# A change to a kernel

A Trainium2 kernel in Tile for eight cores. Each change is traced through the code before it is run; then its result is given, and at the end why.

## The inputs

From the reference program:

~~~python
kernel_name = 'mk_sandwich_d1_jaxref_r4_893377'
~~~

The reference program's inputs, by name, type and shape, before any split over the cores:

~~~text
L0_attn_x: bfloat16 [16, 512, 256]
L0_attn_qkv_w: bfloat16 [256, 768]
L0_attn_qkv_b: bfloat16 [768]
L0_attn_rq_w: bfloat16 [256, 64]
L0_attn_rq_b: bfloat16 [64]
L0_attn_rkv_w: bfloat16 [256, 128]
L0_attn_rkv_b: bfloat16 [128]
L0_attn_rout_w: bfloat16 [64, 256]
L0_attn_rout_b: bfloat16 [256]
L0_attn_out_w: bfloat16 [256, 256]
L0_attn_out_b: bfloat16 [256]
L0_attn_gl_w: bfloat16 [16, 1]
L0_attn_gr_w: bfloat16 [16, 1]
L0_ffn_gate_w: bfloat16 [8, 256]
L0_ffn_w_gate: bfloat16 [8, 256, 352]
L0_ffn_w_up: bfloat16 [8, 256, 352]
L0_ffn_w_down: bfloat16 [8, 352, 256]
L0_ffn_sw_gate: bfloat16 [256, 704]
L0_ffn_sw_up: bfloat16 [256, 704]
L0_ffn_sw_down: bfloat16 [704, 256]
~~~

## The kernel

This version passes the check below. Lines that stand in the diff are not repeated here, as marked.

~~~python
import concourse.bass as bass
import concourse.tile as tile
from concourse import mybir
BF = mybir.dt.bfloat16
# ... lines 5 to 10 stand in the diff
NT = 8
EPS = 1e-5
def input_shard_spec():
    return {"L0_attn_x": (("core_a", "core_b", "hbm"), None, None)}
def kernel(tc, ins, outs):
    nc = tc.nc
# ... lines 17 to 27 stand in the diff
        xin = ins["L0_attn_x"].rearrange("b (t p) d -> p (b t) d", p=128)
        nc.sync.dma_start(out=x[:, 0:4], in_=xin[:, 0:4])
        wqkv = sb.tile([128, 2, 768], BF, name="wqkv")
        nc.scalar.dma_start(out=wqkv[:], in_=ins["L0_attn_qkv_w"].rearrange("(k p) f -> p k f", p=128))
        nc.sync.dma_start(out=x[:, 4:8], in_=xin[:, 4:8])
        wrq = sb.tile([128, 2, 64], BF, name="wrq")
        nc.scalar.dma_start(out=wrq[:], in_=ins["L0_attn_rq_w"].rearrange("(k p) f -> p k f", p=128))
        wrkv = sb.tile([128, 2, 128], BF, name="wrkv")
        nc.scalar.dma_start(out=wrkv[:], in_=ins["L0_attn_rkv_w"].rearrange("(k p) f -> p k f", p=128))
        brow = sb.tile([1, 768 + 64 + 128 + 256 + 32], BF, name="brow")
        O_RQ, O_RKV, O_OUT, O_GL, O_GR = 768, 832, 960, 1216, 1232
        nc.sync.dma_start(out=brow[:, 0:768], in_=ins["L0_attn_qkv_b"].rearrange("(o f) -> o f", o=1))
        nc.sync.dma_start(out=brow[:, O_RQ:O_RQ + 64], in_=ins["L0_attn_rq_b"].rearrange("(o f) -> o f", o=1))
        nc.sync.dma_start(out=brow[:, O_RKV:O_RKV + 128], in_=ins["L0_attn_rkv_b"].rearrange("(o f) -> o f", o=1))
# ... lines 42 to 50 stand in the diff
        nc.scalar.dma_start(out=gw[:], in_=ins["L0_ffn_gate_w"][:, :])
# ... lines 52 to 69 stand in the diff
        V.memset(onesf[:], 1.0)
        ident = sb.tile([128, 128], BF, name="ident")
        G.affine_select(ident[:], ones[:, 0:128], pattern=[[1, 128]], compare_op=A.is_equal, fill=0.0, base=0, channel_multiplier=-1)
        identf = sb.tile([128, 128], F32, name="identf")
        G.affine_select(identf[:], onesf[:], pattern=[[1, 128]], compare_op=A.is_equal, fill=0.0, base=0, channel_multiplier=-1)
        big = sb.tile([128, 256], BF, name="big")
        V.memset(big[:], 3.0e38)
        mmask = sb.tile([128, 256], BF, name="mmask")
# ... lines 78 to 88 stand in the diff
        G.affine_select(z0[:], onec[:], pattern=[[0, 1]], compare_op=A.is_equal, fill=0.0, base=0, channel_multiplier=1)
        z8 = sb.tile([128, 1], F32, name="z8")
        G.affine_select(z8[:], onec[:], pattern=[[0, 1]], compare_op=A.is_ge, fill=0.0, base=-8, channel_multiplier=1)
        pc = sb.tile([128, 16], BF, name="pc")
        V.memset(pc[:], 0.125)
# ... lines 94 to 101 stand in the diff
        G.memset(wkp[:], 0.0)
        bpad = sb.tile([1, 2, 16, 32], BF, name="bpad")
        V.memset(bpad[:], 0.0)
        for j, wp in ((0, wqp), (1, wkp)):
            G.tensor_copy(wp[:, :, :, 0:16], wqkv[:, :, j * 256:(j + 1) * 256].rearrange("p k (h d) -> p k h d", d=16))
            V.tensor_copy(bpad[:, j, :, 0:16], brow[:, j * 256:(j + 1) * 256].rearrange("p (h d) -> p h d", d=16))
        pb = bankB()
        for j in range(8):
            T.matmul(pb[:, j:j + 1], lhsT=bpad[:].rearrange("p a h d -> p (a h d)")[:, j * 128:(j + 1) * 128], rhs=ones[0:1, 0:1], start=True, stop=True)
        bqk = sb.tile([128, 8], F32, name="bqk")
# ... lines 112 to 130 stand in the diff
        V.tensor_copy(glr[:], pb[:, 0:32])
        def ext(dst, src, n, off):
            sv = src.rearrange("p (h d) -> p h d", d=16)
            tmp = wk.tile([128, 16, 16], F32, name="exttmp")
            V.tensor_tensor(tmp[0:n], sv, glr[0:n, off:off + 16].unsqueeze(1).to_broadcast([n, 16, 16]), A.mult)
            red = wk.tile([128, 16], F32, name="extred")
            V.tensor_reduce(red[0:n], tmp[0:n], X, A.add)
            V.tensor_copy(dst[:, :, 16], red[0:n])
            V.tensor_copy(dst[:, :, 0:16], sv)
        wve = sb.tile([128, 2, 16, 17], BF, name="wve")
        for k in range(2):
# ... lines 142 to 149 stand in the diff
        gwT = sb.tile([128, 2, 8], F32, name="gwT")
        V.tensor_copy(gwT[:].rearrange("p k e -> p (k e)"), pbt[:, 0:16])
        mv1 = sb.tile([128, NT, 2], F32, name="mv1")
        rs1 = sb.tile([128, NT], F32, name="rs1")
# ... lines 154 to 175 stand in the diff
                V.bn_aggr(mv1[:, t], st[:])
            rstd(rs1[:, 4 * b:4 * b + 4], mv1[:, 4 * b:4 * b + 4, 1])
            for t in range(4 * b, 4 * b + 4):
                V.tensor_scalar(xn[:, t], x[:, t], mv1[:, t, 0:1], rs1[:, t:t + 1], A.subtract, A.mult)
            bs = slice(512 * b, 512 * b + 512)
            pt = bankB(BF)
            pp = bankB()
            for k in range(2):
                if k:
                    pt = bankB(BF)
                for i in range(4):
                    t = 4 * b + i
                    T.transpose(pt[:, i * 128:(i + 1) * 128], xn[:, t, k * 128:(k + 1) * 128], ident[:])
                    T.matmul(pp[:, k * 64 + i * 16:k * 64 + i * 16 + 16], lhsT=xn[:, t, k * 128:(k + 1) * 128], rhs=poolm[:], start=True, stop=True)
                S.copy(xnT[:, k, bs], pt[:, 0:512])
            V.tensor_copy(poolT[:, :, b * 64:(b + 1) * 64], pp[:, 0:128].rearrange("p (k l) -> p k l", k=2))
            for g in range(4):
                for j, (wp, dst) in enumerate(((wqp, qT), (wkp, kT))):
                    pq = bankB()
                    for k in range(2):
                        T.matmul(pq[:], lhsT=wp[:, k, 4 * g:4 * g + 4].rearrange("p h d -> p (h d)"), rhs=xnT[:, k, bs], start=(k == 0), stop=(k == 1))
                    bias = bqk[:, j * 4 + g:j * 4 + g + 1]
                    if j == 0:
                        S.activation(dst[:, g, bs], pq[:], ACT.Identity, bias=bias)
                    else:
                        V.tensor_scalar(dst[:, g, bs], pq[:], bias, None, A.add)
            for i in range(4):
                t = 4 * b + i
                pv = bankB()
                for k in range(2):
                    T.matmul(pv[:, 0:272], lhsT=xnT[:, k, t * 128:(t + 1) * 128], rhs=wve[:, k].rearrange("p h d -> p (h d)"), start=(k == 0), stop=False)
                T.matmul(pv[:, 0:272], lhsT=ones[0:1, 0:128], rhs=bve[:].rearrange("p h d -> p (h d)"), start=False, stop=True)
                S.copy(vx[:, t, :, 0:17], pv[:, 0:272].rearrange("p (h d) -> p h d", d=17))
            pr = bankB()
            for k in range(2):
                T.matmul(pr[:], lhsT=wrqp[:, k].rearrange("p h d -> p (h d)"), rhs=xnT[:, k, bs], start=(k == 0), stop=(k == 1))
            V.tensor_scalar(rqT[:, bs], pr[:], brqk[:, 0:1], None, A.add)
            pr = bankB()
            for k in range(2):
                T.matmul(pr[:, 0:64], lhsT=wrkp[:, k].rearrange("p h d -> p (h d)"), rhs=poolT[:, k, b * 64:(b + 1) * 64], start=(k == 0), stop=(k == 1))
# ... lines 216 to 252 stand in the diff
            V.reciprocal(sm[:], sm[:])
# ... lines 254 to 310 stand in the diff
                V.tensor_copy(sm, pv[:, :, 17])
            r = wk.tile([128, 16], F32, name="r")
            V.reciprocal(r[:], sm)
            z = wk.tile([128, 16], F32, name="z")
            V.tensor_tensor(z[:], pv[:, :, 16], r[:], A.mult)
            V.tensor_tensor(z[:], z[:], rem[:, :, 16], A.add)
            e = wk.tile([128, 16], F32, name="e")
            S.activation(e[:], z[:], ACT.Exp, scale=-1.0)
            gt = wk.tile([128, 16], F32, name="gt")
            V.tensor_scalar(gt[:], e[:], 1.0, None, A.add)
            V.reciprocal(gt[:], gt[:])
            og = wk.tile([128, 16], F32, name="og")
            V.tensor_scalar(og[:], gt[:], -1.0, 1.0, A.mult, A.add)
            V.tensor_tensor(r[:], r[:], gt[:], A.mult)
            t1 = wk.tile([128, 16, 16], BF, name="t1")
            V.tensor_tensor(t1[:], pv[:, :, 0:16], r[:].unsqueeze(2).to_broadcast([128, 16, 16]), A.mult)
            t2 = wk.tile([128, 16, 16], BF, name="t2")
            V.tensor_tensor(t2[:], rem[:, :, 0:16], og[:].unsqueeze(2).to_broadcast([128, 16, 16]), A.mult)
            mx = wk.tile([128, 256], BF, name="mixed")
            V.tensor_tensor(mx[:], t1[:].rearrange("p h d -> p (h d)"), t2[:].rearrange("p h d -> p (h d)"), A.add)
            pt = bankB(BF)
            for k in range(2):
                T.transpose(pt[:, k * 128:(k + 1) * 128], mx[:, k * 128:(k + 1) * 128], ident[:])
            mT = wk.tile([128, 2, 128], BF, name="mT")
            S.copy(mT[:].rearrange("p a q -> p (a q)"), pt[:, 0:256])
            pa = bankB()
# ... lines 337 to 342 stand in the diff
            V.bn_aggr(mv[:], st[:])
# ... lines 344 to 350 stand in the diff
            V.bn_aggr(mv2[:], st2[:])
            rs2 = wk.tile([128, 1], F32, name="rs", bufs=4)
# ... lines 353 to 358 stand in the diff
            xfT = wk.tile([128, 2, 128], F32, name="xfT")
            S.copy(xfT[:].rearrange("p a q -> p (a q)"), pf[:, 0:256])
            V.tensor_copy(xn2T[:, :, t * 128:(t + 1) * 128], pf[:, 0:256].rearrange("p (a q) -> p a q", a=2))
# ... lines 362 to 437 stand in the diff
            cc.wait_inc(recv, 16, acquire=[every[:]])
        of = outs[0].rearrange("b s d -> (b s) d")
        for r in range(8):
            nc.sync.dma_start(out=of[r * 1024:(r + 1) * 1024, :].rearrange("(t p) d -> p t d", p=128), in_=every[:, r])
~~~

## The check

Each version is built for the chip and then run in the instruction-level simulator with its race detector on. The run must end, and the outputs must be finite and agree with the reference within bounds. A version can fail by a data race, a semaphore race, a deadlock, NaN or inf, wrong values, a read of memory that it has not written, or a refusal by the build. The simulator fills memory that was never written with NaN and refuses most reads of bytes that still belong to an earlier tile. Tile gives a tile its slot at its first write; tiles of one tag take their slots in the order in which the code first writes them, while other ready work may be reordered; a deadlock over slots is found when the kernel is built. The race detector takes semaphore waits and drains, with what follows from them, as order. Queue order serves between TensorE's matmuls and transposes, except in the row-tile case below; on another engine it does not order a compute instruction's write after an earlier compute instruction's read, whatever the distance. It also counts as data races, when nothing orders them, two engines on one PSUM bank and 32-partition quadrant, reads included; two matmuls from different row tiles of one tiling mode into one bank and quadrant; and two Pool instructions in which different Q7 cores both read or both write the same 16 partitions, the cores being counted from each operand's start partition. A wait on an engine's compute instruction covers its earlier compute instructions. Most reads of SBUF or PSUM bytes last written under another tensor's name are refused, padding included.

## Change 1, to the kernel above

~~~diff
--- before.py
+++ after.py
@@ -5,6 +5,7 @@
 F32 = mybir.dt.float32
 I32 = mybir.dt.int32
 U32 = mybir.dt.uint32
+U16 = mybir.dt.uint16
 A = mybir.AluOpType
 ACT = mybir.ActivationFunctionType
 X = mybir.AxisListType.X
@@ -17,11 +18,12 @@
     V, S, G, T = nc.vector, nc.scalar, nc.gpsimd, nc.tensor
     sb = tc.sbuf_pool(name="sb", bufs=1)
     wk = tc.sbuf_pool(name="wk", bufs=2)
-    psA = tc.psum_pool(name="psA", bufs=2)
-    psB = tc.psum_pool(name="psB", bufs=4)
-    with sb as sb, wk as wk, psA as psA, psB as psB:
+    psA = tc.psum_pool(name="psA", bufs=3)
+    psB = tc.psum_pool(name="psB", bufs=5)
+    dr = tc.tile_pool(name="dram", bufs=1, space=bass.MemoryType.DRAM)
+    with sb as sb, wk as wk, psA as psA, psB as psB, dr as dram:
         def bankA():
-            return psA.tile([128, 1024], F32, name="pA", tag="pA")
+            return psA.tile([128, 512], F32, name="pA", tag="pA")
         def bankB(dt=F32):
             return psB.tile([128, 512 if dt is F32 else 1024], dt, name="pB", tag="pB")
         x = sb.tile([128, NT, 256], BF, name="x")
@@ -42,9 +44,12 @@
         nc.sync.dma_start(out=brow[:, O_OUT:O_OUT + 256], in_=ins["L0_attn_out_b"].rearrange("(o f) -> o f", o=1))
         nc.sync.dma_start(out=brow[:, O_GL:O_GL + 16], in_=ins["L0_attn_gl_w"].rearrange("f o -> o f"))
         nc.sync.dma_start(out=brow[:, O_GR:O_GR + 16], in_=ins["L0_attn_gr_w"].rearrange("f o -> o f"))
-        wro = sb.tile([65, 256], BF, name="wro")
-        nc.scalar.dma_start(out=wro[0:64], in_=ins["L0_attn_rout_w"][:, :])
-        nc.scalar.dma_start(out=wro[64:65], in_=ins["L0_attn_rout_b"].rearrange("(o f) -> o f", o=1))
+        wro = sb.tile([128, 256], BF, name="wro")
+        V.memset(wro[:], 0.0)
+        for h in range(4):
+            nc.scalar.dma_start(out=wro[32 * h:32 * h + 16], in_=ins["L0_attn_rout_w"][16 * h:16 * h + 16, :])
+        brr = sb.tile([1, 256], BF, name="brr")
+        nc.scalar.dma_start(out=brr[:], in_=ins["L0_attn_rout_b"].rearrange("(o f) -> o f", o=1))
         wo = sb.tile([128, 2, 256], BF, name="wo")
         nc.scalar.dma_start(out=wo[:], in_=ins["L0_attn_out_w"].rearrange("(k p) f -> p k f", p=128))
         gw = sb.tile([8, 256], BF, name="gw")
@@ -52,18 +57,21 @@
         swg = sb.tile([128, 2, 704], BF, name="swg")
         swu = sb.tile([128, 2, 704], BF, name="swu")
         swd = sb.tile([128, 6, 256], BF, name="swd")
-        nc.sync.dma_start(out=swg[:], in_=ins["L0_ffn_sw_gate"].rearrange("(k p) f -> p k f", p=128))
-        nc.sync.dma_start(out=swu[:], in_=ins["L0_ffn_sw_up"].rearrange("(k p) f -> p k f", p=128))
-        nc.sync.dma_start(out=swd[:, 0:5], in_=ins["L0_ffn_sw_down"][0:640].rearrange("(k p) f -> p k f", p=128))
-        nc.sync.dma_start(out=swd[0:64, 5], in_=ins["L0_ffn_sw_down"][640:704])
         weg = sb.tile([128, 8, 2, 352], BF, name="weg")
         weu = sb.tile([128, 8, 2, 352], BF, name="weu")
         wed = sb.tile([128, 8, 3, 256], BF, name="wed")
-        for e in range(8):
-            nc.sync.dma_start(out=weg[:, e], in_=ins["L0_ffn_w_gate"][e].rearrange("(k p) f -> p k f", p=128))
-            nc.sync.dma_start(out=weu[:, e], in_=ins["L0_ffn_w_up"][e].rearrange("(k p) f -> p k f", p=128))
-            nc.sync.dma_start(out=wed[:, e, 0:2], in_=ins["L0_ffn_w_down"][e, 0:256].rearrange("(k p) f -> p k f", p=128))
-            nc.sync.dma_start(out=wed[0:96, e, 2], in_=ins["L0_ffn_w_down"][e, 256:352])
+        def load_ffn():
+            nc.sync.dma_start(out=swg[:], in_=ins["L0_ffn_sw_gate"].rearrange("(k p) f -> p k f", p=128))
+            nc.sync.dma_start(out=swu[:], in_=ins["L0_ffn_sw_up"].rearrange("(k p) f -> p k f", p=128))
+            nc.sync.dma_start(out=swd[:, 0:5], in_=ins["L0_ffn_sw_down"][0:640].rearrange("(k p) f -> p k f", p=128))
+            nc.sync.dma_start(out=swd[0:64, 5], in_=ins["L0_ffn_sw_down"][640:704])
+            nc.sync.dma_start(out=weg[:].rearrange("p e k f -> p (e k) f"), in_=ins["L0_ffn_w_gate"].rearrange("e (k p) f -> p (e k) f", p=128))
+            nc.sync.dma_start(out=weu[:].rearrange("p e k f -> p (e k) f"), in_=ins["L0_ffn_w_up"].rearrange("e (k p) f -> p (e k) f", p=128))
+            for j in range(2):
+                nc.sync.dma_start(out=wed[:, :, j], in_=ins["L0_ffn_w_down"][:, 128 * j:128 * j + 128].rearrange("e p f -> p e f"))
+            nc.sync.dma_start(out=wed[:, :, 2], in_=ins["L0_ffn_w_down"][:, 224:352].rearrange("e p f -> p e f"))
+            G.memset(wed[0:32, :, 2], 0.0)
+        load_ffn()
         ones = sb.tile([128, 512], BF, name="ones")
         V.memset(ones[:], 1.0)
         onesf = sb.tile([128, 128], F32, name="onesf")
@@ -78,11 +86,10 @@
         G.affine_select(mmask[:, 0:128], big[:, 0:128], pattern=[[1, 128]], compare_op=A.is_gt, fill=0.0, base=0, channel_multiplier=-1)
         G.affine_select(mmask[:, 128:256], big[:, 128:256], pattern=[[-1, 128]], compare_op=A.is_ge, fill=0.0, base=0, channel_multiplier=1)
         V.memset(mmask[0:1, 128:129], 0.0)
-        zf = sb.tile([128, 64], BF, name="zf")
+        zf = sb.tile([128, 16], BF, name="zf")
         V.memset(zf[:], 0.0)
-        lmask = sb.tile([128, 4, 64], BF, name="lmask")
-        for i in range(4):
-            G.affine_select(lmask[:, i], zf[:], pattern=[[-8, 64]], compare_op=A.is_ge, fill=-30000.0, base=128 * i - 8, channel_multiplier=1)
+        lmask = sb.tile([128, 16], BF, name="lmask")
+        G.affine_select(lmask[:], zf[:], pattern=[[-8, 16]], compare_op=A.is_ge, fill=-30000.0, base=-8, channel_multiplier=1)
         onec = sb.tile([128, 1], F32, name="onec")
         V.memset(onec[:], 1.0)
         z0 = sb.tile([128, 1], F32, name="z0")
@@ -94,8 +101,8 @@
         poolm = sb.tile([128, 16], BF, name="poolm")
         G.affine_select(poolm[:], pc[:], pattern=[[-8, 16]], compare_op=A.is_ge, fill=0.0, base=0, channel_multiplier=1)
         G.affine_select(poolm[:], poolm[:], pattern=[[8, 16]], compare_op=A.is_ge, fill=0.0, base=7, channel_multiplier=-1)
-        epsc = sb.tile([128, 1], F32, name="epsc")
-        V.memset(epsc[:], EPS)
+        mhalf = sb.tile([128, 8], F32, name="mhalf")
+        V.memset(mhalf[:], -0.5)
         wqp = sb.tile([128, 2, 16, 32], BF, name="wqp")
         wkp = sb.tile([128, 2, 16, 32], BF, name="wkp")
         G.memset(wqp[:], 0.0)
@@ -112,19 +119,23 @@
         V.tensor_copy(bqk[:], pb[:, 0:8])
         wrqp = sb.tile([128, 2, 4, 32], BF, name="wrqp")
         wrkp = sb.tile([128, 2, 4, 32], BF, name="wrkp")
-        brp = sb.tile([1, 2, 4, 32], BF, name="brp")
+        brp = sb.tile([1, 3, 4, 32], BF, name="brp")
         G.memset(wrqp[:], 0.0)
         G.memset(wrkp[:], 0.0)
         V.memset(brp[:], 0.0)
+        wrvp = sb.tile([128, 2, 4, 32], BF, name="wrvp")
+        G.memset(wrvp[:], 0.0)
+        G.tensor_copy(wrvp[:, :, :, 0:16], wrkv[:, :, 64:128].rearrange("p k (h d) -> p k h d", d=16))
         G.tensor_copy(wrqp[:, :, :, 0:16], wrq[:].rearrange("p k (h d) -> p k h d", d=16))
         G.tensor_copy(wrkp[:, :, :, 0:16], wrkv[:, :, 0:64].rearrange("p k (h d) -> p k h d", d=16))
         V.tensor_copy(brp[:, 0, :, 0:16], brow[:, O_RQ:O_RQ + 64].rearrange("p (h d) -> p h d", d=16))
         V.tensor_copy(brp[:, 1, :, 0:16], brow[:, O_RKV:O_RKV + 64].rearrange("p (h d) -> p h d", d=16))
+        V.tensor_copy(brp[:, 2, :, 0:16], brow[:, O_RKV + 64:O_RKV + 128].rearrange("p (h d) -> p h d", d=16))
         pb = bankB()
-        for j in range(2):
+        for j in range(3):
             T.matmul(pb[:, j:j + 1], lhsT=brp[:, j].rearrange("p h d -> p (h d)"), rhs=ones[0:1, 0:1], start=True, stop=True)
-        brqk = sb.tile([128, 2], F32, name="brqk")
-        V.tensor_copy(brqk[:], pb[:, 0:2])
+        brqk = sb.tile([128, 3], F32, name="brqk")
+        V.tensor_copy(brqk[:], pb[:, 0:3])
         pb = bankB()
         T.matmul(pb[:, 0:32], lhsT=ones[0:1, 0:128], rhs=brow[:, O_GL:O_GL + 32], start=True, stop=True)
         glr = sb.tile([128, 32], F32, name="glr")
@@ -142,8 +153,10 @@
             ext(wve[:, k], wqkv[:, k, 512:768], 128, 0)
         bve = sb.tile([1, 16, 17], BF, name="bve")
         ext(bve[:], brow[:, 512:768], 1, 0)
-        wroe = sb.tile([65, 16, 17], BF, name="wroe")
-        ext(wroe[:], wro[:], 65, 16)
+        wroe = sb.tile([128, 16, 17], BF, name="wroe")
+        ext(wroe[:], wro[:], 128, 16)
+        bre = sb.tile([1, 16, 17], BF, name="bre")
+        ext(bre[:], brr[:], 1, 16)
         pbt = bankB(BF)
         for k in range(2):
             T.transpose(pbt[:, k * 8:(k + 1) * 8], gw[:, k * 128:(k + 1) * 128], ident[0:8, 0:8])
@@ -154,22 +167,22 @@
         xn = sb.tile([128, NT, 256], BF, name="xn", tag="xnm")
         xnT = sb.tile([128, 2, 1024], BF, name="xnT")
         qT = sb.tile([128, 4, 1024], BF, name="qT", tag="qy")
-        kT = sb.tile([128, 4, 1024], BF, name="kT")
+        kT = sb.tile([128, 4, 1024], BF, name="kT", tag="ky")
         vx = sb.tile([128, NT, 16, 18], BF, name="vx")
         V.memset(vx[:, :, :, 17:18], 1.0)
         rqT = sb.tile([128, 1024], BF, name="rqT")
         poolT = sb.tile([128, 2, 128], BF, name="poolT")
         rkbd = sb.tile([128, 2, 4, 64], BF, name="rkbd")
         G.memset(rkbd[:], 0.0)
-        rvT = sb.tile([64, 2, 64], BF, name="rvT")
-        rvbd = sb.tile([128, 2, 2, 4, 16], BF, name="rvbd")
+        rvbd = sb.tile([128, 2, 4, 64], BF, name="rvbd")
         G.memset(rvbd[:], 0.0)
+        rvo = sb.tile([128, 2, 2, 272], BF, name="rvo")
         def rstd(out, var):
+            n = var.shape[-1]
             tmp = wk.tile([128, 8], F32, name="lnv", bufs=4)
-            n = var.shape[-1]
-            S.activation(tmp[:, 0:n], var, ACT.Ln, bias=epsc[:])
-            S.activation(out, tmp[:, 0:n], ACT.Exp, scale=-0.5)
-        for b in range(2):
+            G.tensor_scalar(tmp[:, 0:n], var, EPS, None, A.add)
+            G.tensor_tensor(out, tmp[:, 0:n], mhalf[:, 0:n], A.pow)
+        def stage_a(b):
             for t in range(4 * b, 4 * b + 4):
                 st = wk.tile([128, 6], F32, name="st", bufs=4)
                 V.bn_stats(st[:], x[:, t])
@@ -216,37 +229,33 @@
             for h in range(4):
                 V.tensor_scalar(rkbd[32 * h:32 * h + 32, b, h], pr[32 * h:32 * h + 32, 0:64], brqk[32 * h:32 * h + 32, 1:2], None, A.add)
             pr = bankB()
-            for hh in range(2):
-                for k in range(2):
-                    T.matmul(pr[64 * hh:64 * hh + 64, 0:64], lhsT=poolT[:, k, b * 64:(b + 1) * 64], rhs=wrkv[:, k, 64:128], start=(k == 0), stop=False)
-                T.matmul(pr[64 * hh:64 * hh + 64, 0:64], lhsT=ones[0:1, 0:64], rhs=brow[:, O_RKV + 64:O_RKV + 128], start=False, stop=True)
-            for hh in range(2):
-                V.tensor_copy(rvbd[64 * hh:64 * hh + 64, b, 0, hh], pr[64 * hh:64 * hh + 64, hh * 16:hh * 16 + 16])
-                V.tensor_copy(rvbd[64 * hh:64 * hh + 64, b, 1, 2 + hh], pr[64 * hh:64 * hh + 64, 32 + hh * 16:32 + hh * 16 + 16])
+            for k in range(2):
+                T.matmul(pr[:, 0:64], lhsT=wrvp[:, k].rearrange("p h d -> p (h d)"), rhs=poolT[:, k, b * 64:(b + 1) * 64], start=(k == 0), stop=(k == 1))
+            for h in range(4):
+                V.tensor_scalar(rvbd[32 * h:32 * h + 32, b, h], pr[32 * h:32 * h + 32, 0:64], brqk[32 * h:32 * h + 32, 2:3], None, A.add)
+            for j in range(2):
+                pr = bankB()
+                T.matmul(pr[:, 0:272], lhsT=rvbd[:, b, 2 * j:2 * j + 2].rearrange("p h l -> p (h l)"), rhs=wroe[:].rearrange("p h d -> p (h d)"), start=True, stop=True)
+                S.copy(rvo[:, b, j], pr[:, 0:272])
         sums = sb.tile([128, NT, 16], F32, name="sums")
         x2 = sb.tile([128, NT, 256], F32, name="x2")
         c1 = sb.tile([128, NT], F32, name="c1")
         xn2T = sb.tile([128, 2, 1024], BF, name="xn2T")
-        comb = sb.tile([128, NT, 8], F32, name="comb")
-        iota8 = sb.tile([128, 8], F32, name="iota8")
-        G.iota(iota8[:], pattern=[[1, 8]], base=0, channel_multiplier=0, allow_small_or_imprecise_dtypes=True)
-        loT = [sb.tile([65, 128], BF, name=f"loT{i}") for i in range(2)]
-        for i in range(2):
-            V.memset(loT[i][64:65], 1.0)
-        def remote_out(t):
+        lgs = sb.tile([128, NT, 8], F32, name="lgs")
+        xrow = sb.tile([128, NT, 2, 260], U16, name="xrow")
+        PT = sb.tile([128, 4, 16, 256], BF, name="PT", tag="big32")
+        def latent(t):
             b, i = divmod(t, 4)
             nl = 16 * (i + 1)
             ps = bankB()
             psv = ps[:, 0:4 * nl].rearrange("p (h l) -> p h l", h=4)
             T.matmul(psv, lhsT=rqT[:, t * 128:(t + 1) * 128], rhs=rkbd[:, b, :, 0:nl], start=True, stop=False)
-            T.matmul(psv, lhsT=ident[:], rhs=lmask[:, i, 0:nl].unsqueeze(1).to_broadcast([128, 4, nl]), start=False, stop=True)
+            T.matmul(psv[:, :, nl - 16:nl], lhsT=ident[:], rhs=lmask[:].unsqueeze(1).to_broadcast([128, 4, 16]), start=False, stop=True)
             mx = wk.tile([128, 4], F32, name="lmx")
             V.tensor_reduce(mx[:], psv, X, A.max)
             dl = wk.tile([128, 4, 64], F32, name="ldl")
             V.tensor_tensor(dl[:, :, 0:nl], psv, mx[:].unsqueeze(2).to_broadcast([128, 4, nl]), A.subtract)
             pl = wk.tile([128, 4, 64], BF, name="lp")
-            if nl < 64:
-                G.memset(pl[:, :, nl:64], 0.0)
             S.activation(pl[:, :, 0:nl], dl[:, :, 0:nl], ACT.Exp, scale=0.25)
             sm = wk.tile([128, 4], F32, name="lsm")
             V.tensor_reduce(sm[:], pl[:, :, 0:nl], X, A.add)
@@ -254,57 +263,51 @@
             if i == 0:
                 V.tensor_scalar(sm[:], sm[:], z8[:], None, A.mult)
             pn = wk.tile([128, 4, 64], BF, name="lpn")
-            V.tensor_tensor(pn[:], pl[:], sm[:].unsqueeze(2).to_broadcast([128, 4, 64]), A.mult)
+            if nl < 64:
+                G.memset(pn[:, :, nl:64], 0.0)
+            V.tensor_tensor(pn[:, :, 0:nl], pl[:, :, 0:nl], sm[:].unsqueeze(2).to_broadcast([128, 4, nl]), A.mult)
             pt = bankB(BF)
             for j in range(2):
                 T.transpose(pt[:, j * 128:(j + 1) * 128], pn[:, 2 * j:2 * j + 2].rearrange("p h l -> p (h l)"), ident[:])
             pT = wk.tile([128, 2, 128], BF, name="lpT")
             S.copy(pT[:].rearrange("p a q -> p (a q)"), pt[:, 0:256])
-            po = bankB()
+            pr = bankB()
             for j in range(2):
-                T.matmul(po[0:64, 0:128], lhsT=rvbd[:, b, j].rearrange("p h d -> p (h d)"), rhs=pT[:, j], start=(j == 0), stop=(j == 1))
-            lt = loT[t % 2]
-            S.copy(lt[0:64], po[0:64, 0:128])
-            pr = bankB()
-            T.matmul(pr[:, 0:272], lhsT=lt[:], rhs=wroe[:].rearrange("p h d -> p (h d)"), start=True, stop=True)
-            rem = wk.tile([128, 16, 17], F32, name="rem")
-            S.copy(rem[:].rearrange("p h d -> p (h d)"), pr[:, 0:272])
-            return rem
-        PT = [sb.tile([128, 16, 256], BF, name=f"PT{i}") for i in range(3)]
+                T.matmul(pr[:, 0:272], lhsT=pT[:, j], rhs=rvo[:, b, j], start=(j == 0), stop=False)
+            T.matmul(pr[:, 0:272], lhsT=ones[0:1, 0:128], rhs=bre[:].rearrange("p h d -> p (h d)"), start=False, stop=True)
+            return pr[:, 0:272].rearrange("p (h d) -> p h d", d=17)
         def scores(t):
             b, i = divmod(t, 4)
             w = 256 if i < 3 else 128
-            dst = PT[t % 3]
-            for u in range(4):
-                hp, gp = divmod(u, 2)
-                ps = bankA()
-                for hb in range(2):
-                    hh = hp * 2 + hb
+            for gp in range(2):
+                for hh in range(4):
+                    ps = bankA()
+                    rows = slice(32 * hh, 32 * hh + 32)
                     for gi in range(2):
-                        g = gp * 2 + gi
-                        o = hb * 512 + gi * 256
-                        T.matmul(ps[:, o:o + w], lhsT=kT[32 * hh:32 * hh + 32, g, t * 128:(t + 1) * 128], rhs=qT[32 * hh:32 * hh + 32, g, t * 128:t * 128 + w], start=True, stop=True)
-                d = dst[:, u * 4:u * 4 + 4, 0:w]
-                S.activation(d, ps[:].rearrange("p (s q) -> p s q", s=4)[:, :, 0:w], ACT.Exp, scale=0.25)
-                V.tensor_tensor(d, d, mmask[:, 0:w].unsqueeze(1).to_broadcast([128, 4, w]), A.min)
-        def slot(h):
-            g, hh = divmod(h, 4)
-            hp, hb = divmod(hh, 2)
-            gp, gi = divmod(g, 2)
-            return (hp * 2 + gp) * 4 + hb * 2 + gi
+                        T.matmul(ps[:, gi * 256:gi * 256 + w], lhsT=kT[rows, gp * 2 + gi, t * 128:(t + 1) * 128], rhs=qT[rows, gp * 2 + gi, t * 128:t * 128 + w], start=True, stop=True)
+                    so = gp * 8 + hh * 2
+                    d = PT[:, t % 4, so:so + 2, 0:w]
+                    S.activation(d, ps[:].rearrange("p (s q) -> p s q", s=2)[:, :, 0:w], ACT.Exp, scale=0.25)
+                    if hh == 3 or (hh == 1 and gp == 1):
+                        V.tensor_tensor(d, d, mmask[:, 0:w].unsqueeze(1).to_broadcast([128, 2, w]), A.min)
+                    else:
+                        G.affine_select(d[:, :, 0:128], d[:, :, 0:128], pattern=[[0, 2], [1, 128]], compare_op=A.is_gt, fill=0.0, base=0, channel_multiplier=-1)
+                        if w == 256:
+                            G.affine_select(d[:, :, 128:256], d[:, :, 128:256], pattern=[[0, 2], [-1, 128]], compare_op=A.is_ge, fill=0.0, base=0, channel_multiplier=1)
+                            G.memset(d[0:1, :, 128:129], 0.0)
         def local_pv(t):
             b, i = divmod(t, 4)
             pv = bankB()
             for h in range(16):
                 o = pv[:, h * 18:(h + 1) * 18]
-                s = slot(h)
+                g, hh = divmod(h, 4)
+                s = 8 * (g // 2) + 2 * hh + g % 2
                 if i > 0:
-                    T.matmul(o, lhsT=PT[(t - 1) % 3][:, s, 128:256], rhs=vx[:, t - 1, h], start=True, stop=False)
-                T.matmul(o, lhsT=PT[t % 3][:, s, 0:128], rhs=vx[:, t, h], start=(i == 0), stop=True)
+                    T.matmul(o, lhsT=PT[:, (t - 1) % 4, s, 128:256], rhs=vx[:, t - 1, h], start=True, stop=False)
+                T.matmul(o, lhsT=PT[:, t % 4, s, 0:128], rhs=vx[:, t, h], start=(i == 0), stop=True)
             return pv[:, 0:288].rearrange("p (h d) -> p h d", d=18)
-        def post(t, pv, rem):
+        def mix(t, pv, rem, sm):
             b, i = divmod(t, 4)
-            sm = sums[:, t]
             if i == 0:
                 V.tensor_scalar(sm, pv[:, :, 17], z0[:], None, A.add)
             else:
@@ -337,6 +340,8 @@
             for k in range(2):
                 T.matmul(pa[:, 0:256], lhsT=mT[:, k], rhs=wo[:, k], start=(k == 0), stop=False)
             T.matmul(pa[:, 0:256], lhsT=ones[0:1, 0:128], rhs=brow[:, O_OUT:O_OUT + 256], start=False, stop=True)
+            return pa
+        def norm1(t, pa):
             st = wk.tile([128, 6], F32, name="st", bufs=4)
             mv = wk.tile([128, 2], F32, name="mv", bufs=4)
             V.bn_stats(st[:], pa[:, 0:256])
@@ -344,7 +349,8 @@
             rs = wk.tile([128, 1], F32, name="rs", bufs=4)
             rstd(rs[:], mv[:, 1:2])
             V.scalar_tensor_tensor(x2[:, t], pa[:, 0:256], rs[:], x[:, t], A.mult, A.add)
-            V.scalar_tensor_tensor(c1[:, t:t + 1], mv[:, 0:1], -1.0, rs[:], A.mult, A.mult)
+            G.tensor_tensor(c1[:, t:t + 1], mv[:, 0:1], rs[:], A.mult)
+        def norm2(t):
             st2 = wk.tile([128, 6], F32, name="st", bufs=4)
             mv2 = wk.tile([128, 2], F32, name="mv", bufs=4)
             V.bn_stats(st2[:], x2[:, t])
@@ -353,6 +359,8 @@
             rstd(rs2[:], mv2[:, 1:2])
             xf = wk.tile([128, 256], F32, name="xf")
             V.tensor_scalar(xf[:], x2[:, t], mv2[:, 0:1], rs2[:], A.subtract, A.mult)
+            for c in range(2):
+                G.tensor_copy(xrow[:, t, c, 0:256].bitcast(BF), xf[:])
             pf = bankB()
             for k in range(2):
                 T.transpose(pf[:, k * 128:(k + 1) * 128], xf[:, k * 128:(k + 1) * 128], identf[:])
@@ -362,76 +370,259 @@
             pl = bankB()
             for k in range(2):
                 T.matmul(pl[:, 0:8], lhsT=xfT[:, k], rhs=gwT[:, k], start=(k == 0), stop=(k == 1))
-            lg = wk.tile([128, 8], F32, name="lg")
-            V.tensor_copy(lg[:], pl[:, 0:8])
-            m8 = wk.tile([128, 8], F32, name="m8")
-            i8 = wk.tile([128, 8], U32, name="i8")
-            V.max(m8[:], lg[:])
-            V.max_index(i8[:], m8[:], lg[:])
-            i8f = wk.tile([128, 2], F32, name="i8f")
-            V.tensor_copy(i8f[:], i8[:, 0:2])
-            nm = wk.tile([128, 1], F32, name="nm")
-            V.tensor_scalar(nm[:], m8[:, 0:1], -1.0, None, A.mult)
-            ex = wk.tile([128, 8], F32, name="ex")
-            zz = wk.tile([128, 1], F32, name="zz")
-            S.activation(ex[:], m8[:], ACT.Exp, bias=nm[:], accum_out=zz[:])
-            den = wk.tile([128, 1], F32, name="den")
-            V.tensor_tensor(den[:], ex[:, 0:1], ex[:, 1:2], A.add)
+            V.tensor_copy(lgs[:, t], pl[:, 0:8])
+        NB = 23
+        iota8 = sb.tile([128, 8], F32, name="iota8")
+        G.iota(iota8[:], pattern=[[1, 8]], base=0, channel_multiplier=0, allow_small_or_imprecise_dtypes=True)
+        e1024 = sb.tile([128, 8], F32, name="e1024")
+        G.iota(e1024[:], pattern=[[1024, 8]], base=0, channel_multiplier=0, allow_small_or_imprecise_dtypes=True)
+        thr = sb.tile([128, 8, 8], F32, name="thr")
+        G.iota(thr[:], pattern=[[0, 8], [128, 8]], base=0, channel_multiplier=0, allow_small_or_imprecise_dtypes=True)
+        bio = sb.tile([128, NB], F32, name="bio")
+        G.iota(bio[:], pattern=[[1, NB]], base=0, channel_multiplier=0, allow_small_or_imprecise_dtypes=True)
+        prow = sb.tile([128, 1], F32, name="prow")
+        G.iota(prow[:], pattern=[[0, 1]], base=0, channel_multiplier=1, allow_small_or_imprecise_dtypes=True)
+        for t in range(NT):
+            for c in range(2):
+                G.iota(xrow[:, t, c, 256:258].bitcast(U32), pattern=[[0, 1]], base=1024 * c + 128 * t, channel_multiplier=1)
+        ustr = sb.tile([128, 128], BF, name="ustr")
+        G.affine_select(ustr[:], ones[:, 0:128], pattern=[[1, 128]], compare_op=A.is_gt, fill=0.0, base=0, channel_multiplier=-1)
+        M = sb.tile([128, NT, 8], BF, name="M")
+        pos = sb.tile([128, NT, 2], U32, name="pos")
+        xbuf = dram.tile([8192, 260], U16, name="xbuf")
+        ybuf = dram.tile([2048, 256], BF, name="ybuf")
+        scat = []
+        zrow = sb.tile([128, 260], U16, name="zrow")
+        V.memset(zrow[:], 0)
+        nc.sync.dma_start(out=xbuf[:].rearrange("(p r) c -> p r c", p=128), in_=zrow[:].unsqueeze(1).to_broadcast([128, 64, 260]))
+        def route(ts):
+            n = len(ts)
+            t0 = ts[0]
+            tt = slice(t0, t0 + n)
+            m8 = wk.tile([128, n, 8], F32, name="m8")
+            i8 = wk.tile([128, n, 8], U32, name="i8")
+            for j in range(n):
+                V.max(m8[:, j], lgs[:, t0 + j])
+                V.max_index(i8[:, j], m8[:, j], lgs[:, t0 + j])
+            i8f = wk.tile([128, n, 2], F32, name="i8f")
+            V.tensor_copy(i8f[:], i8[:, :, 0:2])
+            M1 = wk.tile([128, n, 8], F32, name="M1")
+            M2 = wk.tile([128, n, 8], F32, name="M2")
+            ib = iota8[:].unsqueeze(1).to_broadcast([128, n, 8])
+            V.tensor_tensor(M1[:], ib, i8f[:, :, 0:1].to_broadcast([128, n, 8]), A.is_equal)
+            V.tensor_tensor(M2[:], ib, i8f[:, :, 1:2].to_broadcast([128, n, 8]), A.is_equal)
+            V.tensor_tensor(M[:, tt], M1[:], M2[:], A.add)
+            pr = bankB()
+            for j, t in enumerate(ts):
+                o = pr[:, j * 8:j * 8 + 8]
+                for u in range(t):
+                    T.matmul(o, lhsT=ones[:, 0:128], rhs=M[:, u], start=(u == 0), stop=False)
+                T.matmul(o, lhsT=ustr[:], rhs=M[:, t], start=(t == 0), stop=True)
+            R = wk.tile([128, n, 8], F32, name="R")
+            V.tensor_tensor(R[:], pr[:, 0:8 * n].rearrange("p (t e) -> p t e", e=8), e1024[:].unsqueeze(1).to_broadcast([128, n, 8]), A.add)
+            V.tensor_tensor(M1[:], M1[:], R[:], A.mult)
+            V.tensor_tensor(M2[:], M2[:], R[:], A.mult)
+            pf_ = wk.tile([128, n, 2], F32, name="posf")
+            V.tensor_reduce(pf_[:, :, 0], M1[:], X, A.add)
+            V.tensor_reduce(pf_[:, :, 1], M2[:], X, A.add)
+            V.tensor_copy(pos[:, tt], pf_[:])
+            ex = wk.tile([128, n, 8], F32, name="ex")
+            V.tensor_tensor(ex[:], m8[:], m8[:, :, 0:1].to_broadcast([128, n, 8]), A.subtract)
+            S.activation(ex[:], ex[:], ACT.Exp)
+            zz = wk.tile([128, n], F32, name="zz")
+            V.tensor_reduce(zz[:], ex[:], X, A.add)
+            den = wk.tile([128, n], F32, name="den")
+            V.tensor_tensor(den[:], ex[:, :, 0], ex[:, :, 1], A.add)
             V.scalar_tensor_tensor(den[:], zz[:], 1e-20, den[:], A.mult, A.add)
             V.reciprocal(den[:], den[:])
-            cw = wk.tile([128, 2], F32, name="cw")
-            V.tensor_scalar(cw[:], ex[:, 0:2], den[:], 2.5, A.mult, A.mult)
-            m1 = wk.tile([128, 8], F32, name="m1")
-            V.tensor_scalar(m1[:], iota8[:], i8f[:, 0:1], cw[:, 0:1], A.is_equal, A.mult)
-            m2 = wk.tile([128, 8], F32, name="m2")
-            V.tensor_scalar(m2[:], iota8[:], i8f[:, 1:2], cw[:, 1:2], A.is_equal, A.mult)
-            V.tensor_tensor(comb[:, t], m1[:], m2[:], A.add)
+            for c in range(2):
+                V.scalar_tensor_tensor(xrow[:, tt, c, 258:260].bitcast(F32).rearrange("p t o -> p (t o)"), ex[:, :, c], 2.5, den[:], A.mult, A.mult)
+        def dispatch(t):
+            for c in range(2):
+                ins_ = G.indirect_dma_start(out=xbuf[:], out_offset=bass.IndirectOffsetOnAxis(ap=pos[:, t, c:c + 1], axis=0), in_=xrow[:, t, c], in_offset=None)
+                for o in scat:
+                    tc.declare_no_dep(ins_.ins, o.ins, reason="rows of different assignments are different rows")
+                scat.append(ins_)
+        def slow_attention():
+            mask2 = wk.tile([128, 256], BF, name="mask2", bufs=1)
+            zz = wk.tile([128, 256], BF, name="zz2", bufs=1)
+            V.memset(zz[:], 0.0)
+            G.affine_select(mask2[:, 0:128], zz[:, 0:128], pattern=[[1, 128]], compare_op=A.is_ge, fill=-3.0e38, base=0, channel_multiplier=-1)
+            V.memset(mask2[:, 0:1], -3.0e38)
+            G.affine_select(mask2[:, 128:256], zz[:, 128:256], pattern=[[-1, 128]], compare_op=A.is_gt, fill=-3.0e38, base=0, channel_multiplier=1)
+            for t in range(NT):
+                b, i = divmod(t, 4)
+                w = 256 if i else 128
+                lo = 0 if i else 128
+                pv = bankB()
+                for h in range(16):
+                    g, hh = divmod(h, 4)
+                    rows = slice(32 * hh, 32 * hh + 32)
+                    ps = bankA()
+                    T.matmul(ps[:, 0:w], lhsT=qT[rows, g, t * 128:(t + 1) * 128], rhs=kT[rows, g, (t + 1) * 128 - w:(t + 1) * 128], start=True, stop=True)
+                    sc = wk.tile([128, 256], F32, name="ssc")
+                    V.tensor_tensor(sc[:, 0:w], ps[:, 0:w], mask2[:, lo:256], A.add)
+                    mx = wk.tile([128, 1], F32, name="smx")
+                    V.tensor_reduce(mx[:], sc[:, 0:w], X, A.max)
+                    V.tensor_scalar(sc[:, 0:w], sc[:, 0:w], mx[:], None, A.subtract)
+                    pe = wk.tile([128, 256], BF, name="spe")
+                    S.activation(pe[:, 0:w], sc[:, 0:w], ACT.Exp, scale=0.25)
+                    if i == 0:
+                        V.memset(pe[0:1, 0:w], 0.0)
+                    pt = bankB(BF)
+                    for j in range(w // 128):
+                        T.transpose(pt[:, j * 128:(j + 1) * 128], pe[:, j * 128:(j + 1) * 128], ident[:])
+                    pT = wk.tile([128, 256], BF, name="spT")
+                    V.tensor_copy(pT[:, 0:w], pt[:, 0:w])
+                    for j in range(w // 128):
+                        T.matmul(pv[:, h * 18:(h + 1) * 18], lhsT=pT[:, j * 128:(j + 1) * 128], rhs=vx[:, t - w // 128 + 1 + j, h], start=(j == 0), stop=(j == w // 128 - 1))
+                sm = wk.tile([128, 16], F32, name="ssm")
+                pa = mix(t, pv[:, 0:288].rearrange("p (h d) -> p h d", d=18), latent(t), sm[:])
+                norm1(t, pa)
+                norm2(t)
+            route([0, 1, 2, 3])
+            route([4, 5, 6, 7])
+        stage_a(0)
+        stage_a(1)
+        rems, pas = {}, {}
+        for s in range(NT + 3):
+            t = s - 3
+            if 0 <= t:
+                norm2(t)
+            t = s - 2
+            if 0 <= t < NT:
+                norm1(t, pas.pop(t))
+            t = s - 1
+            if 0 <= t < NT:
+                pas[t] = mix(t, local_pv(t), rems.pop(t), sums[:, t])
+            if s < NT:
+                scores(s)
+                rems[s] = latent(s)
+            if s == 6:
+                route([0, 1, 2, 3])
+        route([4, 5, 6, 7])
+        mxs = wk.tile([128, 2], F32, name="mxs")
+        flat = sums[:].rearrange("p t h -> p (t h)")
+        V.tensor_reduce(mxs[:, 0:1], flat, X, A.max)
+        V.tensor_reduce(mxs[:, 1:2], flat, X, A.min)
+        bad = wk.tile([128, 2], F32, name="bad")
+        V.tensor_scalar(bad[:, 0:1], mxs[:, 0:1], 1e30, None, A.is_gt)
+        V.tensor_scalar(bad[:, 1:2], mxs[:, 1:2], 1e-30, None, A.is_lt)
+        badb = wk.tile([128, 1], BF, name="badb")
+        V.tensor_tensor(badb[:], bad[:, 0:1], bad[:, 1:2], A.add)
+        pb = bankB()
+        T.matmul(pb[0:1, 0:1], lhsT=badb[:], rhs=ones[:, 0:1], start=True, stop=True)
+        badi = sb.tile([1, 1], I32, name="badi")
+        V.tensor_copy(badi[:], pb[0:1, 0:1])
+        flag = nc.values_load(badi[0:1, 0:1], min_val=0, max_val=256)
+        with tc.If(flag > 0):
+            slow_attention()
         for t in range(NT):
-            scores(t)
-            rem = remote_out(t)
-            pv = local_pv(t)
-            post(t, pv, rem)
-        y = sb.tile([128, NT, 256], F32, name="y", tag="qy")
-        for e in range(-1, 8):
-            nf = 6 if e < 0 else 3
-            F = 704 if e < 0 else 352
-            for b in range(2):
-                bs = slice(512 * b, 512 * b + 512)
-                hs = wk.tile([128, 6, 512], BF, name="hs")
-                for f in range(nf):
-                    n = min(128, F - f * 128)
-                    ps = bankA()
-                    for j in range(2):
-                        for k in range(2):
-                            w = ((swg, swu)[j][:, k, f * 128:f * 128 + n] if e < 0 else (weg, weu)[j][:, e, k, f * 128:f * 128 + n])
-                            T.matmul(ps[0:n, j * 512:(j + 1) * 512], lhsT=w, rhs=xn2T[:, k, bs], start=(k == 0), stop=(k == 1))
-                    sg = wk.tile([128, 512], BF, name="sg")
-                    S.activation(sg[0:n], ps[0:n, 0:512], ACT.Silu)
-                    V.tensor_tensor(hs[0:n, f], sg[0:n], ps[0:n, 512:1024], A.mult)
-                for i in range(4):
-                    t = 4 * b + i
-                    po = bankB()
-                    for f in range(nf):
-                        n = min(128, F - f * 128)
-                        T.matmul(po[:, 0:256], lhsT=hs[0:n, f, i * 128:(i + 1) * 128], rhs=(swd[0:n, f] if e < 0 else wed[0:n, e, f]), start=(f == 0), stop=(f == nf - 1))
-                    if e < 0:
-                        S.copy(y[:, t], po[:, 0:256])
-                    else:
-                        V.scalar_tensor_tensor(y[:, t], po[:, 0:256], comb[:, t, e:e + 1], y[:, t], A.mult, A.add)
+            dispatch(t)
+        pc_ = bankB()
+        for t in range(NT):
+            T.matmul(pc_[:, 0:8], lhsT=ones[:, 0:128], rhs=M[:, t], start=(t == 0), stop=(t == NT - 1))
+        cnt = sb.tile([128, 8], F32, name="cnt")
+        V.tensor_copy(cnt[:], pc_[:, 0:8])
+        g8 = wk.tile([128, 8, 8], F32, name="g8")
+        V.tensor_tensor(g8[:], cnt[:].unsqueeze(2).to_broadcast([128, 8, 8]), thr[:], A.is_gt)
+        nbk = wk.tile([128, 8], F32, name="nbk")
+        V.tensor_reduce(nbk[:], g8[:], X, A.add)
+        inc = wk.tile([128, 8], F32, name="inc")
+        V.tensor_tensor_scan(inc[:], onesf[:, 0:8], nbk[:], 0.0, A.mult, A.add)
+        ge = wk.tile([128, NB, 8], F32, name="ge")
+        V.tensor_tensor(ge[:], bio[:].unsqueeze(2).to_broadcast([128, NB, 8]), inc[:].unsqueeze(1).to_broadcast([128, NB, 8]), A.is_ge)
+        eb = wk.tile([128, NB], F32, name="eb")
+        V.tensor_reduce(eb[:], ge[:], X, A.add)
+        V.tensor_tensor(ge[:], ge[:], nbk[:].unsqueeze(1).to_broadcast([128, NB, 8]), A.mult)
+        jb = wk.tile([128, NB], F32, name="jb")
+        V.tensor_reduce(jb[:], ge[:], X, A.add)
+        V.tensor_tensor(jb[:], bio[:], jb[:], A.subtract)
+        V.tensor_tensor(ge[:], iota8[:].unsqueeze(1).to_broadcast([128, NB, 8]), eb[:].unsqueeze(2).to_broadcast([128, NB, 8]), A.is_equal)
+        V.tensor_tensor(ge[:], ge[:], cnt[:].unsqueeze(1).to_broadcast([128, NB, 8]), A.mult)
+        nr = wk.tile([128, NB], F32, name="nr")
+        V.tensor_reduce(nr[:], ge[:], X, A.add)
+        V.scalar_tensor_tensor(nr[:], jb[:], -128.0, nr[:], A.mult, A.add)
+        oob = sb.tile([128, NB], F32, name="oob")
+        V.tensor_scalar(oob[:], nr[:], prow[:], 1.0e6, A.is_le, A.mult)
+        tab = sb.tile([1, 2, 24], I32, name="tab")
+        V.memset(tab[:], 0)
+        V.tensor_scalar(eb[:], eb[:], 7.0, None, A.min)
+        V.tensor_scalar(jb[:], jb[:], 7.0, 128.0, A.min, A.mult)
+        V.tensor_copy(tab[:, 0, 0:NB], eb[0:1])
+        V.scalar_tensor_tensor(tab[:, 1, 0:NB], eb[0:1], 1024.0, jb[0:1], A.mult, A.add)
+        ysh = sb.tile([128, NT, 256], F32, name="ysh", tag="qy")
+        for b in range(2):
+            bs = slice(512 * b, 512 * b + 512)
+            hs = wk.tile([128, 6, 512], BF, name="hs", bufs=1)
+            for f in range(6):
+                n = min(128, 704 - f * 128)
+                pg, pu = bankA(), bankA()
+                for w, pp in ((swg, pg), (swu, pu)):
+                    for k in range(2):
+                        T.matmul(pp[0:n], lhsT=w[:, k, f * 128:f * 128 + n], rhs=xn2T[:, k, bs], start=(k == 0), stop=(k == 1))
+                sg = wk.tile([128, 512], BF, name="sg")
+                S.activation(sg[0:n], pg[0:n], ACT.Silu)
+                V.tensor_tensor(hs[0:n, f], sg[0:n], pu[0:n], A.mult)
+            for i in range(4):
+                t = 4 * b + i
+                po = bankB()
+                for f in range(6):
+                    n = min(128, 704 - f * 128)
+                    T.matmul(po[:, 0:256], lhsT=hs[0:n, f, i * 128:(i + 1) * 128], rhs=swd[0:n, f], start=(f == 0), stop=(f == 5))
+                S.copy(ysh[:, t], po[:, 0:256])
+        _, ev = nc.values_load_multi_w_load_instructions(tab[0:1, 0, 0:NB], engines=[mybir.EngineType.PE], min_val=0, max_val=7, skip_runtime_bounds_check_because="clamped to 0..7 when the table is built")
+        _, rv = nc.values_load_multi_w_load_instructions(tab[0:1, 1, 0:NB], engines=[mybir.EngineType.SP], min_val=0, max_val=8064, skip_runtime_bounds_check_because="expert <= 7 and block <= 7 are clamped when the table is built")
+        yscat = []
+        for blk in range(NB):
+            xg = wk.tile([128, 260], U16, name="xg", bufs=4)
+            nc.sync.dma_start(out=xg[:], in_=xbuf[bass.ds(rv[blk], 128), :])
+            di = wk.tile([128, 1], U32, name="di", bufs=4)
+            V.tensor_tensor(di[:], xg[:, 256:258].bitcast(U32), oob[:, blk:blk + 1], A.max)
+            pt = bankB(BF)
+            for k in range(2):
+                T.transpose(pt[:, k * 128:(k + 1) * 128], xg[:, k * 128:(k + 1) * 128].bitcast(BF), ident[:])
+            xgT = wk.tile([128, 2, 128], BF, name="xgT")
+            V.tensor_copy(xgT[:].rearrange("p a q -> p (a q)"), pt[:, 0:256])
+            e = ev[blk]
+            pg, pu = bankA(), bankA()
+            for w, pp in ((weg, pg), (weu, pu)):
+                for f in range(3):
+                    fo = (0, 128, 224)[f]
+                    for k in range(2):
+                        T.matmul(pp[:, f * 128:(f + 1) * 128], lhsT=w[:, bass.ds(e, 1), k, fo:fo + 128].rearrange("p a f -> p (a f)"), rhs=xgT[:, k], start=(k == 0), stop=(k == 1))
+            sg = wk.tile([128, 384], BF, name="sge")
+            S.activation(sg[:], pg[:, 0:384], ACT.Silu)
+            hh = wk.tile([128, 3, 128], BF, name="hh")
+            V.tensor_tensor(hh[:].rearrange("p f q -> p (f q)"), sg[:], pu[:, 0:384], A.mult)
+            po = bankB()
+            for f in range(3):
+                T.matmul(po[:, 0:256], lhsT=hh[:, f], rhs=wed[:, bass.ds(e, 1), f, :].rearrange("p a f -> p (a f)"), start=(f == 0), stop=(f == 2))
+            yo = wk.tile([128, 256], BF, name="yo", bufs=4)
+            S.activation(yo[:], po[:, 0:256], ACT.Copy, scale=xg[:, 258:260].bitcast(F32))
+            ins_ = G.indirect_dma_start(out=ybuf[:], out_offset=bass.IndirectOffsetOnAxis(ap=di[:], axis=0), in_=yo[:], in_offset=None, bounds_check=2047, oob_is_err=False)
+            for o in yscat:
+                tc.declare_no_dep(ins_.ins, o.ins, reason="rows of different assignments are different rows")
+            yscat.append(ins_)
         mine = sb.tile([128, NT, 256], BF, name="mine", tag="xnm")
-        every = sb.tile([128, 8, NT, 256], BF, name="every")
+        every = sb.tile([128, 8, NT, 256], BF, name="every", tag="big32")
         mv3 = sb.tile([128, NT, 2], F32, name="mv3")
+        rs3 = sb.tile([128, NT], F32, name="rs3")
+        y2 = sb.tile([128, 2, NT, 256], BF, name="y2", tag="ky")
+        for c in range(2):
+            nc.sync.dma_start(out=y2[:, c], in_=ybuf[c * 1024:(c + 1) * 1024, :].rearrange("(t p) d -> p t d", p=128))
         for t in range(NT):
             st = wk.tile([128, 6], F32, name="st", bufs=4)
-            V.bn_stats(st[:], y[:, t])
+            V.tensor_tensor(y2[:, 0, t], y2[:, 0, t], y2[:, 1, t], A.add)
+            V.tensor_tensor(ysh[:, t], y2[:, 0, t], ysh[:, t], A.add)
+            V.bn_stats(st[:], ysh[:, t])
             V.bn_aggr(mv3[:, t], st[:])
-        rs3 = sb.tile([128, NT], F32, name="rs3")
         rstd(rs3[:], mv3[:, :, 1])
         for t in range(NT):
             cc_ = wk.tile([128, 1], F32, name="cc_")
-            V.scalar_tensor_tensor(cc_[:], mv3[:, t, 0:1], rs3[:, t:t + 1], c1[:, t:t + 1], A.mult, A.subtract)
-            V.tensor_scalar(y[:, t], y[:, t], rs3[:, t:t + 1], cc_[:], A.mult, A.subtract)
-            V.tensor_tensor(mine[:, t], y[:, t], x2[:, t], A.add)
+            V.scalar_tensor_tensor(cc_[:], mv3[:, t, 0:1], rs3[:, t:t + 1], c1[:, t:t + 1], A.mult, A.add)
+            V.tensor_scalar(ysh[:, t], ysh[:, t], rs3[:, t:t + 1], cc_[:], A.mult, A.subtract)
+            V.tensor_tensor(mine[:, t], ysh[:, t], x2[:, t], A.add)
         with tc.collective(replica_groups=[list(range(8))], shared_outs=[every[:]], sems=1) as cc:
             (recv,) = cc.sems
             cc.remote_dma_broadcast_einops(every[:].rearrange("p r t d -> p r (t d)"), mine[:].rearrange("p t d -> p (t d)"), remote_sem=recv, repeat="R p f -> S p R f")
~~~

### Trace

1. Hunks in order.
 - `U16` is added. `psA` becomes 3 buffers of [128,512] F32, `psB` becomes 5, and a DRAM pool appears.
 - `wro` becomes 128 rows, zeroed, with heads at 32h. The bias moves to `brr`.
 - FFN weight loads are merged. `wed[:, :, 2]` holds rows 224:352 with partitions 0:32 zeroed.
 - `lmask` shrinks to 16 columns, and `mhalf` replaces `epsc`.
 - `wrvp`, the third `brp` row, `bre` and `rvo` are added. `rstd` moves to Pool with `A.pow`.
 - `latent` replaces `remote_out` and returns PSUM.
 - `scores` uses one bank per `hh` and masks partly on Pool. `PT` has four slots.
 - `post` splits into `mix`, `norm1` and `norm2`, skewed over 11 trips.
 - `route`, `dispatch`, the `tc.If` fallback, 23 expert blocks with register offsets, and the scatters through `xbuf` and `ybuf` are added.
 - `y2` takes tag `ky`, `every` takes `big32`, and `ysh` takes `qy`.

2. PSUM size. `psA` takes 3 × 2 KiB and `psB` takes 5 × 2 KiB: 8 banks, exactly full.

3. SBUF. Old `PT` plus `every` took 24576 + 32768 bytes; now one 32768 slot serves both. `hs` drops from 12288 to 6144. That frees 30720. Additions: `xrow` 8320, `rvo` 2176, `xg` 2080, `yo` 2048, `ssc`/`spe`/`spT` 4096, `hh` 1536, `ge` 1472, and, net of the smaller tiles dropped, about 7 KB of smaller tiles. `y2` reuses `kT`'s 8192. The total falls slightly, so space is not at issue.

4. Can `psB` deadlock with held tiles? At trip s, `pas[s-2]` and `rems[s-1]` are live. `norm2` adds `pf` and then `pl`, at most 4. `norm1` ends `pas`. `mix` adds `pv`; `pv` and `rem` are consumed before `mx`, then come `pt` and `pa`. `latent` adds `ps`, `pt` and `pr` beside `pa(s-1)`: 4. At s = 6 `route` adds one to two held. In the fallback `pv` and latent's `pr` are held beside rotating ones. Five slots suffice. `psA` holds `pg` and `pu` together, 2 of 3.

5. Row tiles in `scores`. For `hh`, both `gi` matmuls use `rows` 32hh and one `ps`; another `hh` takes another tile. Two live tiles never share a bank, so no bank sees two row tiles at once. For i = 3, w = 128, and ACT reads only `0:w` of each 256.

6. `PT` reads. `local_pv(t)` runs at s = t+1, after `scores(t)`, and reads slots (t-1)%4 and t%4. With i > 0, tile t-1 has i ≤ 2 and w = 256, so columns 128:256 were written. Slot order is 8(g//2)+2hh+g%2; `so+gi` = 8gp+2hh+gi agrees. The Pool masks use the comparisons of `mmask`, and `d[0:1, :, 128:129]` is zeroed. All Pool operands start at partition 0, so core numbering agrees.

7. `latent`. The old mask was p+128i-8-8l ≥ 0. With l = 16i+l' it becomes p-8-8l', base -8. For l < 16i the least value is 128i-8-8(16i-1) = 0, so no mask is needed. `pn[:, :, nl:64]` is zeroed before the transpose reads it. `rvo[:, b, j]` is `rvbd` (rows 32h+d, block per head) times `wroe`, whose heads also sit at 32h. Rows 16..31 of each block are zero in both `wrvp` and `brp`. `bre` adds the bias once.

8. `mix` takes `rem` and `pv` from PSUM, but each VectorE op names only one: `pv` with `r`, then `z` with `rem`, then `rem` with `og`. This meets the Trainium skill's PSUM rule of at most one PSUM tensor input. The Pool operands in `rstd` (`mv`, `tmp`, `mhalf`) are SBUF. The skill does not say whether Pool takes `pow`.

9. Sign of `c1`. It was -mean·rs with a final subtract; it is now mean·rs with a final add. `cc_` is unchanged.

10. Expert slices. `fo` = 0, 128, 224 repeats units 224..255; `wed[0:32, :, 2]` zeroed after its DMA drops the duplicates. That is a WAW pair on one tile, which Tile orders.

11. Routing. `ustr` keeps j > p, an exclusive count; earlier tiles come through `ones`. `route([0..3])` at s = 6 follows `norm2(3)`. Positions are 1024e+rank, below 8192. Block count is at most 16+7 = 23 = `NB`. For block b, `eb` counts experts with inc ≤ b and `jb` is the index within the expert. `nr` = count - 128jb, and `oob` is 1e6 where nr ≤ p. Surplus blocks give count 0 and nr ≤ 0, so all their rows are skipped by `bounds_check=2047`. The largest start is 7·1024+896 = 8064, ending at 8192.

12. Unwritten reads? `xbuf` is fully zeroed by the `zrow` DMA. In `xrow`, 0:256 comes from `norm2`, 256:258 from the iota, and 258:260 from `route`; rows are 520 bytes, so the 4-byte views at 512 and 516 are aligned. `ybuf`'s 2048 rows are the ids 1024c+128t+p, each scattered once, so `y2` reads written rows.

13. Are the undeclared-order scatters a race? `declare_no_dep` drops pairs among scatters only; rows differ since ranks are unique per expert and ids are unique. Each later scatter issues from the Pool queue after the first one, which waited for the zero DMA. The question is whether the `xg` load waits for all 16 scatters, and the `y2` load for all 23, or only the last. The edges kept are those from a reader to every writer of the tile, if Tile's history retains them. The printed lines neither confirm nor deny that, so this stays the open risk.

14. Tag reuse. `ysh`, `y2`, `mine` and `every` start after the last readers of `qT`, `kT`, `xn` and `PT`, the `If` included. Peers write `every` remotely; the collective names it in `shared_outs`, and peers wait for its ready signals, so an early peer does not land in `PT`.

15. The fallback `If`: sums lie between 1e-30 and 1e30 for ordinary inputs (query 0 gets 1 from `z0`), so `flag` is 0. The body is still built; its matmul operands share partitions `rows`, and its tags are separate or shared at equal shape.

16. Weighing. Arithmetic, banks, slots and initialisation all close. The riskiest new accesses are the scatters into `xbuf` and `ybuf`, closed for row overlap by unique ranks and ids, with reader order left to Tile; after those come builder limits on Pool `pow` and 23 registers. No certain failure appears, so a pass is the more likely result, with a DRAM race the main alternative.

Verdict before the run: it passes the check (chance of passing: 66 in 100).

### Result

The version passed the check.

## Why change 1 passed

A near version produced NaN or inf:

~~~text
concourse.bass_interp.WorkerFailure: Worker process crashed during simulation: 1 (exit code 1), 2 (exit code 1), 3 (exit code 1), 4 (exit code 1), 5 (exit code 1), 6 (exit code 1), 7 (exit code 1), 8 (exit code 1)
Worker 1 raised bass_rust.NonfiniteError: xrow_289 has 3 nan elements, 0.009014423076923078%
(The other workers' errors are in this exception's `raised`, and on stderr.)
~~~

From that version to this one:

~~~diff
--- before.py
+++ after.py
@@ -6,4 +6,5 @@
 I32 = mybir.dt.int32
 U32 = mybir.dt.uint32
+U16 = mybir.dt.uint16
 A = mybir.AluOpType
 ACT = mybir.ActivationFunctionType
@@ -242,5 +243,5 @@
         xn2T = sb.tile([128, 2, 1024], BF, name="xn2T")
         lgs = sb.tile([128, NT, 8], F32, name="lgs")
-        xrow = sb.tile([128, NT, 2, 260], BF, name="xrow")
+        xrow = sb.tile([128, NT, 2, 260], U16, name="xrow")
         PT = sb.tile([128, 4, 16, 256], BF, name="PT", tag="big32")
         def latent(t):
@@ -360,5 +361,5 @@
             V.tensor_scalar(xf[:], x2[:, t], mv2[:, 0:1], rs2[:], A.subtract, A.mult)
             for c in range(2):
-                G.tensor_copy(xrow[:, t, c, 0:256], xf[:])
+                G.tensor_copy(xrow[:, t, c, 0:256].bitcast(BF), xf[:])
             pf = bankB()
             for k in range(2):
@@ -389,7 +390,10 @@
         M = sb.tile([128, NT, 8], BF, name="M")
         pos = sb.tile([128, NT, 2], U32, name="pos")
-        xbuf = dram.tile([8192, 260], BF, name="xbuf")
+        xbuf = dram.tile([8192, 260], U16, name="xbuf")
         ybuf = dram.tile([2048, 256], BF, name="ybuf")
         scat = []
+        zrow = sb.tile([128, 260], U16, name="zrow")
+        V.memset(zrow[:], 0)
+        nc.sync.dma_start(out=xbuf[:].rearrange("(p r) c -> p r c", p=128), in_=zrow[:].unsqueeze(1).to_broadcast([128, 64, 260]))
         def route(ts):
             n = len(ts)
@@ -572,5 +576,5 @@
         yscat = []
         for blk in range(NB):
-            xg = wk.tile([128, 260], BF, name="xg", bufs=4)
+            xg = wk.tile([128, 260], U16, name="xg", bufs=4)
             nc.sync.dma_start(out=xg[:], in_=xbuf[bass.ds(rv[blk], 128), :])
             di = wk.tile([128, 1], U32, name="di", bufs=4)
@@ -578,5 +582,5 @@
             pt = bankB(BF)
             for k in range(2):
-                T.transpose(pt[:, k * 128:(k + 1) * 128], xg[:, k * 128:(k + 1) * 128], ident[:])
+                T.transpose(pt[:, k * 128:(k + 1) * 128], xg[:, k * 128:(k + 1) * 128].bitcast(BF), ident[:])
             xgT = wk.tile([128, 2, 128], BF, name="xgT")
             V.tensor_copy(xgT[:].rearrange("p a q -> p (a q)"), pt[:, 0:256])
~~~

The weak place is the mixed row `xrow`: 256 bf16 values, then a U32 id and an F32 gate weight laid over two 16-bit columns each. `U16` in `xrow`, `xbuf` and `xg` keeps those raw halves from being judged as numbers; `.bitcast(BF)` gives the payload its meaning only where it is written and transposed.

The near version declared all three BF, and the run stopped with `xrow_289 has 3 nan elements`, 0.009014423076923078%. That is 3 of 33280 = 128 × 260, the size of one `xrow[:, t, c]`, likely the source of a dispatch scatter. Three elements are fewer than one unwritten column of 128. Ids reach at most 2047, so both halves are finite as bf16, and so is the upper half of a finite weight. The payload is computed alike in the version that passed, whose outputs are finite, and `zrow` does not touch `xrow`. What remains is the low mantissa halves of three weights, which have a NaN pattern when read as bf16. The message does not state the rule, but with the pass it supports it: where a tile is read without a bitcast, as `xrow` is by the dispatch scatter, the nonfinite check reads bytes as the tile's dtype.

A second gap closes beside it: `zrow` zeroes all 128 × 64 = 8192 rows of `xbuf`, because a block loads 128 rows even where fewer were scattered. The near run stopped at `xrow`, so that gap by itself is not run. The pass settles nothing about the chip.

The trace in hindsight. The forecast was right. Step 12 came nearest: it closed the unwritten `xbuf` rows with the `zrow` DMA and checked the 4-byte views at bytes 512 and 516. It did not ask what a float dtype would make of those raw halves, which is the near version's failure; step 1 lists `U16` without using it.



The pass settles, for this build and simulator, step 8's doubt over `pow` on Pool, step 13's over the readers' order after the scatters, and step 16's over the two 23-entry register loads. Step 13 was left open as a guess about Tile's history. Step 14's ready signals and step 15's "ordinary inputs" also rest on nothing printed.

To carry over. When a change packs integer ids or float32 words into a row of 16-bit elements, check that the tile and every buffer it passes through has an integer dtype, with bitcasts where the float payload is used, and that rows which are loaded but may not be scattered are filled first.
